# A change to a kernel

A Trainium2 kernel in raw Bass. Each change is traced through the code before it is run; then its result is given, and at the end why.

## The inputs

From the reference program:

~~~python
kernel_name = 'mk_xattn_ffn_d1_seqx_r4_4ec89c'
~~~

The reference program's inputs, by name, type and shape:

~~~text
x: float32 [16, 128, 256]
ctx_1024: float32 [16, 128, 256]
L0_xattn_q_w: float32 [256, 256]
L0_xattn_k_w: float32 [256, 256]
L0_xattn_norm_w: float32 [256]
L0_xattn_gate_w: float32 [256, 256]
L0_xattn_gate_b: float32 [256]
L0_ffn_combine_weights: float32 [2048, 8]
L0_ffn_top_idx: int32 [512, 8]
L0_ffn_W1: float32 [8, 256, 1024]
L0_ffn_b1: float32 [8, 1024]
L0_ffn_W2: float32 [8, 1024, 256]
L0_ffn_b2: float32 [8, 256]
~~~

## The kernel

This version passes the check below. Parts that the changes do not touch are left out, as marked.

~~~python
import concourse.bass as bass
from concourse import mybir
from contextlib import ExitStack
def build_xattn_moe(nc, x_in, ctx_in, q_w, k_w, norm_w, gate_w, gate_b, comb_w, top_idx, W1, b1, W2, b2, out):
    F32, F32R, BF16, I32, U32 = (mybir.dt.float32, mybir.dt.float32r, mybir.dt.bfloat16,
                                 mybir.dt.int32, mybir.dt.uint32)
    ALU, ACT = mybir.AluOpType, mybir.ActivationFunctionType
    ds = bass.ds
    P = 128
    NB, S, H = x_in.shape
    N = NB * S
    KH = H // P
    NPAIR = NB // 2
    SCALE = float(H) ** -0.5
    C, NE = top_idx.shape
    FF = W1.shape[2]
    NF = FF // P
    NT = C // P
    ROW = H + NE
    LN_EPS, RMS_EPS = 1e-5, 1e-6
    PIECE = 512
    W1C = KH * FF
    WC = W1C + NF * H
    IDX_PARTS = 4
    NCH = 4
    CH = WC // NCH
    DUP = 1024.0
# ... lines 28 to 30 left out
    with ctx:
        def sb(name, shape, dt=F32):
            return ctx.enter_context(nc.sbuf_tensor(name, shape, dt))
        def sem(name):
            return ctx.enter_context(nc.semaphore(name))
        rows_dram = nc.dram_tensor("token_rows", [N, ROW], F32, kind="Internal").ap()
        ident = sb("ident", [P, P])
        causal = sb("causal", [P, 2 * S])
# ... lines 39 to 49 stand in the diff
        idx_rows = sb("idx_rows", [P, C * NE], I32)
        x3 = x_all[:, :].rearrange("p (b h) -> p b h", h=H)
        bn6 = sb("bn6", [P, NB, 6])
        mv = sb("mv", [P, NB, 2])
        pow_in = sb("pow_in", [P, 2, NB])
        pow_out = sb("pow_out", [P, 2, NB])
        half_neg = sb("half_neg", [P, 2, NB])
        rms_t = sb("rms_t", [P, NB])
        rms = sb("rms", [P, NB])
        h = sb("h", [P, 2, 2, H])
        hn_cnat = sb("hn_cnat", [P, 2, 2 * 2 * H])
        normed = sb("normed", [P, 2, 2, H])
# ... lines 62 to 72 stand in the diff
        xn2 = sb("xn2", [P, 2, 2, H])
        mx = sb("mx", [P, 2])
        neg_mx = sb("neg_mx", [P, 2])
# ... lines 76 to 82 left out
        w_raw = sb("w_raw", [P, WC])
        w_hi = sb("w_hi", [P, 2, WC], F32R)
        w_lo = sb("w_lo", [P, 2, WC], F32R)
        x_hi = sb("x_hi", [P, 2, KH, C], F32R)
        x_lo = sb("x_lo", [P, 2, KH, C], F32R)
        g_hi = sb("g_hi", [P, 2, C], F32R)
        g_lo = sb("g_lo", [P, 2, C], F32R)
        seen = sb("seen", [P, NT, C], BF16)
        junk = sb("junk", [P, C], BF16)
        total = sb("total", [P, NT])
        factor = sb("factor", [P, NT])
        skip_f = sb("skip_f", [P, NT])
        gidx = sb("gidx", [P, 2, NT], I32)
        sidx = sb("sidx", [P, NT], I32)
        xg = x_all[:, 0:2 * NT * ROW].rearrange("p (s t r) -> p s t r", s=2, t=NT)
        accg = x_all[:, 2 * NT * ROW:2 * NT * ROW + NT * H].rearrange("p (t h) -> p t h", h=H)
        b2_bc = hn_cnat[:, :, :].rearrange("p a c -> p (a c)")
        g32 = keysT[:, :, :, :].rearrange("p f k c -> p f (k c)")
        newrow = h[:, :, :, :].rearrange("p s b h -> p (s b) h")
        banks = [ctx.enter_context(nc.psum_tensor(f"bank{i}", [P, 512], F32)) for i in range(8)]
        ps_hnT = banks[0][:, :].rearrange("p (k b t) -> p k b t", k=KH, b=2)
        ps_cT = banks[1][:, :].rearrange("p (k b t) -> p k b t", k=KH, b=2)
        ps_q = banks[2][:, :].rearrange("p (k t) -> p k t", k=KH)
        ps_log = [banks[3][:, 0:2 * S], banks[4][:, 0:2 * S]]
        ps_gate = banks[5][:, :].rearrange("p (b t) -> p b t", b=2)
        ps_pT = banks[6][:, :].rearrange("p (b j s) -> p b j s", b=2, j=2)
# ... lines 109 to 111 left out
        ps_down = [b[:, 0:H] for b in banks[4:8]]
# ... lines 113 to 116 left out
        bc_in = sem("broadcasts_loaded")
        bias_in = sem("bias_loaded")
        b2_in = sem("b2_loaded")
        idx_in = sem("idx_loaded")
        idxrows_in = sem("idx_rows_loaded")
        comb_in = sem("combine_copied")
        w_in = [sem(f"w_chunk_loaded{c}") for c in range(NCH)]
        consts = sem("pool_constants")
        ident_rdy = sem("ident_ready")
# ... lines 126 to 131 stand in the diff
        x_steps = sem("x_stats_steps")
        h_rdy = sem("h_ready")
        hn_rdy = sem("hn_ready")
# ... lines 135 to 141 stand in the diff
        q_ev = sem("qT_ready")
        log_mm = sem("logits_product")
        log_rdy = sem("masked_logits_max")
        neg_rdy = sem("neg_max_ready")
        exp_rdy = sem("exp_done")
        pT_mm = sem("probs_transposed")
        pT_ev = sem("probsT_ready")
        gate_mm = sem("gate_product")
        gate_rdy = sem("gate_logit_ready")
        tanh_rdy = sem("tanh_done")
        pv_mm = sem("values_product")
# ... lines 153 to 155 left out
        mix_rdy = sem("mixed_ready")
# ... lines 157 to 160 left out
        rstd_rdy = sem("x2_rstd_ready")
        shift_rdy = sem("x2_shift_ready")
        xn_rdy = sem("xn2_ready")
# ... lines 164 to 169 stand in the diff
        first_rows_in = [sem(f"first_rows_gathered{t}") for t in range(NT)]
        acc_in = sem("sums_gathered")
        scat = sem("sums_scattered")
# ... lines 173 to 187 left out
        def take_waits(eng):
            eng.sem_inc(waits_taken, 1)
        def each_item(eng, body):
            body(0, 0, 0)
            with eng.Fori(0, 3) as i:
# ... lines 193 to 198 stand in the diff
            return isinstance(item, int) and item == 7
        def w_chunk(e, c):
            if c < KH:
                return W1[ds(e, 1), c * P:(c + 1) * P, :].rearrange("e p f -> p (e f)")
            t = NF // (NCH - KH)
            return W2[ds(e, 1), (c - KH) * t * P:(c - KH + 1) * t * P, :].rearrange("e (f p) d -> p (e f) d", p=P)
        def w_chunk_dst(c):
            dst = w_raw[:, c * CH:(c + 1) * CH]
            return dst if c < KH else dst.rearrange("p (f d) -> p f d", d=H)
        @block.sync
        def _(sp):
            x_v = x_in.rearrange("b s h -> s b h")
            c_v = ctx_in.rearrange("b s h -> s b h")
            def row_broadcast(dst, vec):
                n = vec.shape[0]
                return sp.dma_start(dst, vec.rearrange("(a h) -> a h", a=1).broadcast_to([P, n]))
            def load_x(g, b0, b1_):
                sp.dma_start(x3[:, b0:b1_, :], x_v[:, b0:b1_, :]).then_inc(x_in_s[g], 16)
            def load_ctx(p):
                sp.dma_start(cnat[:, p % 2, :, :], c_v[:, 2 * p:2 * p + 2, :]).then_inc(c_in_s[p % 2], 16)
            def load_weight(n, w, loaded):
                sp.dma_start(wts[:, n, :, :], w.rearrange("(k p) h -> p k h", p=P)).then_inc(loaded, 16)
# ... lines 221 to 224 left out
            for n in range(2):
                row_broadcast(norm_w_bc[:, n * H:(n + 1) * H], norm_w).then_inc(bc_in, 16)
            sp.dma_start(norm_wT[:, :], norm_w.rearrange("(k p) -> p k", p=P), allow_slow_non_contiguous=True)\
                .then_inc(bc_in, 16)
            load_ctx(0)
            load_weight(2, gate_w, gatew_in)
            row_broadcast(gate_b_bc[:, :], gate_b).then_inc(bc_in, 16)
            load_x(2, 4, 10)
            load_ctx(1)
            load_x(3, 10, NB)
            for c in range(NCH):
                sp.dma_start(w_chunk_dst(c), w_chunk(0, c)).then_inc(w_in[c], 16)
            sp.dma_start(bias_rows[:, :], b1.rearrange("e (f p) -> (e f) p", p=P)).then_inc(bias_in, 16)
            sp.dma_start(idx_all[:, :, :], top_idx.rearrange("(p t) e -> p t e", t=NT)).then_inc(idx_in, 16)
            sp.dma_start(rows_dram[:, H:ROW], comb_w).then_inc(comb_in, 16)
            out_v = out.rearrange("b s h -> s b h")
            rows_v = rows_dram.rearrange("(b s) r -> s b r", s=S)
            for p in range(1, NPAIR + 1):
                if p + 1 < NPAIR:
                    sp.wait_ge(pv_mm, p)
                    load_ctx(p + 1)
                r = p - 1
                sp.wait_ge(x2_rdy, r + 1)
                sp.dma_start(out_v[:, 2 * r:2 * r + 2, :], x2[:, r % 2, :, :]).then_inc(x2_out[r % 2], 16)
                sp.wait_ge(xn_rdy, 2 * r + 2)
                sp.dma_start(rows_v[:, 2 * r:2 * r + 2, 0:H], xn2[:, r % 2, :, :]).then_inc(xn_out[r % 2], 16)
                if p <= IDX_PARTS:
                    n = C * NE // IDX_PARTS
                    row_broadcast(idx_rows[:, r * n:(r + 1) * n], top_idx.rearrange("c e -> (c e)")[r * n:(r + 1) * n])\
                        .then_inc(idxrows_in, 16)
                if r == NPAIR - 1:
# ... lines 256 to 268 stand in the diff
            g = nc.gpsimd
            g.memset(junk[:, :], 0.0).then_inc(warm_rdy, 1)
            g.memset(ident[:, :], 0.0).then_inc(consts, 1)
            g.memset(half_neg[:, :, :], -0.5).then_inc(consts, 1)
            g.memset(causal[:, :], 0.0).then_inc(consts, 1)
            g.memset(seen[:, :, :], 1.0).then_inc(consts, 1)
            pool.wait_ge(consts, 4)
            g.affine_select(out=ident[:, :], in_=ident[:, :], compare_op=ALU.not_equal, fill=1.0, base=0,
                            pattern=[[-1, P]], channel_multiplier=1).then_inc(ident_rdy, 1)
            g.affine_select(out=causal[:, 0:S], in_=causal[:, 0:S], compare_op=ALU.is_ge, fill=MASKED, base=0,
                            pattern=[[-1, S]], channel_multiplier=1).then_inc(ident_rdy, 1)
            def x_powers(b0, b1_, n):
                pool.wait_ge(st_x, n)
                g.tensor_tensor(pow_out[:, :, b0:b1_], pow_in[:, :, b0:b1_], half_neg[:, :, b0:b1_], ALU.pow)\
                    .then_inc(pow_rdy, 1)
            def normed_rows(p, s):
                pool.wait_ge(hn_rdy, 2 * p + 2)
                g.tensor_tensor(normed[:, s, :, :].rearrange("p b h -> p (b h)"),
                                hn[:, s, :, :].rearrange("p b h -> p (b h)"), norm_w_bc[:, :], ALU.mult)\
                    .then_inc(n_rdy, 1)
            x_powers(0, 2, 1)
            x_powers(2, 4, 2)
            pool.wait_ge(bc_in, 64)
            normed_rows(0, 0)
# ... lines 293 to 317 stand in the diff
                take_waits(pool)
                for t in range(NT):
# ... lines 320 to 333 left out
            for s in range(2):
                pool.wait_ge(xn_out[s], 16 * (NPAIR // 2) + 16)
                pool.wait_ge(x2_out[s], 16 * (NPAIR // 2) + 16)
# ... lines 337 to 340 left out
            def expert(e, s, use):
                if not is_last(e):
                    pool.wait_ge(gidx_rdy, e + 2)
                    gather_rows(1 - s)
                if not is_first(e):
# ... lines 346 to 348 left out
            each_item(pool, expert)
# ... lines 350 to 352 left out
        def _(act):
            a = nc.scalar
            for s in range(2):
# ... lines 356 to 384 stand in the diff
                for b in range(2):
                    a.activation(xn2[:, s, b, :], x2[:, s, b, :], ACT.Identity, bias=shift2[:, s, b:b + 1],
                                 scale=rstd2[:, s, b:b + 1]).then_inc(xn_rdy, 1)
            def expert0_hi(p):
                col = ds(p * PIECE, PIECE)
                a.copy(w_hi[:, 0, col], w_raw[:, col]).then_inc(whi_rdy, 1)
            def attention(p, s, use):
                for b in range(2):
# ... lines 393 to 416 stand in the diff
            a.copy(biasT[:, :], banks[0][:, 0:NE * NF]).then_inc(setup_ev, 1)
            def x_hi_part(e, s):
                for k in range(KH):
                    act.wait_ge(xT_mm, KH * e + k + 1)
                    a.copy(x_hi[:, s, k, :], ps_xT[k][:, :]).then_inc(xhi_rdy, 1)
            x_hi_part(0, 0)
            def expert(e, s, use):
                for f in range(NF):
                    act.wait_ge(up_mm, NF * e + f + 1)
                    bias = biasT[:, ds(e * NF + f, 1)]
                    a.activation(g32[:, f % 2, :], ps_up[f % 2][:, :], ACT.Gelu_apprx_tanh, bias=bias)
                    a.activation(g_hi[:, f % 2, :], ps_up[f % 2][:, :], ACT.Gelu_apprx_tanh, bias=bias)\
                        .then_inc(g_rdy, 1)
                    if not is_last(e):
                        if f % 2 == 0:
                            act.wait_ge(w_in[f // 2], 16 * e + 32)
                        col = slice(f * PIECE, (f + 1) * PIECE)
                        a.copy(w_hi[:, 1 - s, col], w_raw[:, col]).then_inc(whi_rdy, 1)
                        if f == 4:
                            x_hi_part(e + 1, 1 - s)
            each_item(act, expert)
        @block.vector
        def _(dve):
            v = nc.vector
            steps = [0]
            def x_stats(b0, b1_, group):
                dve.wait_ge(x_in_s[group], 16)
                for b in range(b0, b1_):
                    v.bn_stats(bn6[:, b, :], x3[:, b, :]).then_inc(x_steps, 1)
                steps[0] += b1_ - b0
                dve.wait_ge(x_steps, steps[0])
                for b in range(b0, b1_):
                    v.bn_aggr(mv[:, b, :], bn6[:, b, :]).then_inc(x_steps, 1)
                steps[0] += b1_ - b0
            def x_variances(b0, b1_):
                dve.wait_ge(x_steps, steps[0])
                v.tensor_scalar(pow_in[:, 0, b0:b1_], mv[:, b0:b1_, 1], LN_EPS, None, ALU.add)
                v.tensor_scalar(pow_in[:, 1, b0:b1_], mv[:, b0:b1_, 1], 1.0 + RMS_EPS, LN_EPS * RMS_EPS,
                                ALU.mult, ALU.add).then_inc(st_x, 1)
            def x_rms(b0, b1_, n):
                dve.wait_ge(pow_rdy, n)
                v.tensor_tensor(rms_t[:, b0:b1_], pow_in[:, 1, b0:b1_], pow_out[:, 1, b0:b1_], ALU.mult)\
# ... lines 459 to 461 left out
                v.tensor_tensor(rms[:, b0:b1_], rms_t[:, b0:b1_], pow_out[:, 0, b0:b1_], ALU.mult)\
# ... lines 463 to 465 left out
            def hn_rows(p, s):
                for b in range(2):
                    v.tensor_scalar(hn[:, s, b, :], x_all[:, ds((2 * p + b) * H, H)], mvf[:, ds(4 * p + 2 * b, 1)],
                                    pow_out[:, 1, ds(2 * p + b, 1)], ALU.subtract, ALU.mult).then_inc(hn_rdy, 1)
            def h_rows(p, s, reused=True):
                if reused:
                    dve.wait_ge(xh_rdy, p - 1)
                    dve.wait_ge(diff_rdy, 2 * p - 2)
# ... lines 474 to 479 stand in the diff
            hn_rows(0, 0)
# ... lines 481 to 486 stand in the diff
            x_rms(0, 4, 2)
# ... lines 488 to 494 stand in the diff
                        dve.wait_ge(pv_mm, p + 1)
                        dve.wait_ge(ri_rdy, p + 1)
                    v.scalar_tensor_tensor(diff[:, b, :], ps_pv[:, b, :], rinv[:, b:b + 1], h[:, s, b, :],
                                           ALU.mult, ALU.subtract).then_inc(diff_rdy, 1)
            def mix(p):
# ... lines 500 to 506 stand in the diff
                dve.wait_ge(x2_out[s], 16 * use + 16)
                v.scalar_tensor_tensor(x2[:, s, :, :].rearrange("p b h -> p (b h)"),
                                       diff[:, :, :].rearrange("p b h -> p (b h)"), 0.5, x_plus_h[:, s, :],
                                       ALU.mult, ALU.add).then_inc(x2_rdy, 1)
            def stats2(p, s):
                dve.wait_ge(x2_rdy, p + 1)
                for b in range(2):
                    v.bn_stats(bn6b[:, b, :], x2[:, s, b, :]).then_inc(st2, 1)
            def aggr2(p, s):
# ... lines 516 to 520 left out
                v.tensor_scalar(var_eps[:, s, :], mv2[:, s, :, 1], LN_EPS, None, ALU.add).then_inc(ve_rdy, 1)
            def shift(r, s):
# ... lines 523 to 539 stand in the diff
                    dve.wait_ge(log_mm, 2 * p + b + 1)
                    take_waits(dve)
                    v.tensor_tensor_reduce(out=probs[:, b, :], in0=ps_log[b], in1=causal[:, :], scale=1.0,
                                           scalar=-3.0e38, op0=ALU.add, op1=ALU.max, accum_out=mx[:, b:b + 1])\
                        .then_inc(log_rdy, 1)
                for b in range(2):
                    dve.wait_ge(log_rdy, 2 * p + b + 1)
                    v.tensor_scalar(neg_mx[:, b:b + 1], mx[:, b:b + 1], -SCALE, None, ALU.mult).then_inc(neg_rdy, 1)
# ... lines 548 to 556 stand in the diff
                else:
                    dve.wait_ge(mix_rdy, p)
# ... lines 559 to 564 stand in the diff
                    aggr2(p - 1, 1 - s)
                    if not is_last(p):
# ... lines 567 to 580 stand in the diff
            last_s = (NPAIR - 1) % 2
            def last_pair_diff(b):
                v.scalar_tensor_tensor(diff[:, b, :], ps_pv[:, b, :], rinv[:, b:b + 1], h[:, last_s, b, :],
                                       ALU.mult, ALU.subtract).then_inc(last_steps, 1)
            dve.wait_ge(mix_rdy, NPAIR - 1)
            dve.wait_ge(ri_rdy, NPAIR)
            dve.wait_ge(pv_mm, NPAIR)
            last_pair_diff(0)
            last_pair_diff(1)
            shift(NPAIR - 2, 1 - last_s)
            dve.wait_ge(tanh_rdy, NPAIR)
            for b in range(2):
                dve.wait_ge(last_steps, b + 1)
                v.scalar_tensor_tensor(diff[:, b, :], gate_t[:, b * H:(b + 1) * H], 1.0, diff[:, b, :],
                                       ALU.add, ALU.mult).then_inc(last_steps, 1)
            dve.wait_ge(xh_rdy, NPAIR)
            dve.wait_ge(x2_out[last_s], 16 * (NPAIR // 2))
            for b in range(2):
                dve.wait_ge(last_steps, b + 3)
                x2_half = v.scalar_tensor_tensor(x2[:, last_s, b, :], diff[:, b, :], 0.5,
                                                 x_plus_h[:, last_s, b * H:(b + 1) * H], ALU.mult, ALU.add)
                x2_half.then_inc(last_steps if b == 0 else x2_rdy, 1)
            for b in range(2):
                if b == 0:
                    dve.wait_ge(last_steps, 5)
                else:
                    dve.wait_ge(x2_rdy, NPAIR)
# ... lines 608 to 614 stand in the diff
                    v.tensor_tensor(x_lo[:, s, k, :], ps_xT[k][:, :], x_hi[:, s, k, :].bitcast(F32), ALU.subtract)\
                        .then_inc(xlo_rdy, 1)
            def add_bias(e, tiles):
                dve.wait_ge(acc_in, 16 * NT * (e + 1))
                dve.wait_ge(fac_rdy, e + 1)
                for t in tiles:
                    v.scalar_tensor_tensor(accg[:, t, :], b2_bc[:, ds(e * H, H)], factor[:, t:t + 1], accg[:, t, :],
                                           ALU.mult, ALU.add).then_inc(accb_rdy, 1)
            def new_sums(e):
                dve.wait_ge(accb_rdy, NT * e + NT)
                for t in range(NT):
                    dve.wait_ge(out_mm, NT * e + t + 1)
                    v.scalar_tensor_tensor(newrow[:, t, :], ps_down[t], factor[:, t:t + 1],
                                           accg[:, t, :], ALU.mult, ALU.add).then_inc(new_rdy, 1)
            TOTALS_AT = (1, 2, 3, 4)
            rows_by_expert = idx_rows[:, :].rearrange("p (c e) -> p e c", e=NE)
            def slot_total(e, t):
                v.scalar_tensor_tensor(junk[:, :], rows_by_expert[:, ds(e, 1), :].rearrange("p a c -> p (a c)"),
                                       idx_f[:, ds(t * NE + e, 1)], seen[:, t, :], ALU.is_equal, ALU.mult,
                                       accum_out=total[:, t:t + 1]).then_inc(tot_rdy, 1)
            x_lo_part(0, 0)
            def expert(e, s, use):
                if not is_last(e):
                    if not is_first(e):
                        dve.wait_ge(acc_in, 16 * NT * e)
                    v.tensor_copy(gidx[:, 1 - s, :], idx_all[:, :, ds(e + 1, 1)].rearrange("p t a -> p (t a)"))\
                        .then_inc(gidx_rdy, 1)
                for f in range(NF):
                    dve.wait_ge(g_rdy, NF * e + f + 1)
                    v.tensor_tensor(g_lo[:, f % 2, :], g32[:, f % 2, :], g_hi[:, f % 2, :].bitcast(F32), ALU.subtract)\
                        .then_inc(glo_rdy, 1)
                    if f == 0 and not is_first(e):
                        new_sums(e - 1)
                    if not is_last(e):
                        col = slice(f * PIECE, (f + 1) * PIECE)
                        dve.wait_ge(whi_rdy, 8 * e + 8 + f + 1)
                        v.tensor_tensor(w_lo[:, 1 - s, col], w_raw[:, col], w_hi[:, 1 - s, col].bitcast(F32),
                                        ALU.subtract).then_inc(wlo_rdy, 1)
                        if f == 5:
                            x_lo_part(e + 1, 1 - s)
                    if f in TOTALS_AT:
                        n = TOTALS_AT.index(f)
                        if is_first(e) and n == 0:
                            dve.wait_ge(idxrows_in, 16 * IDX_PARTS)
                            dve.wait_ge(idx_rdy, 1)
                            dve.wait_ge(consts, 4 + NT)
                        if not is_first(e):
                            dve.wait_ge(tot_rdy, NT * e + n)
                        elif n:
                            dve.wait_ge(tot_rdy, n)
                        slot_total(e, n)
                    if f == 6:
                        dve.wait_ge(tot_rdy, NT * e + NT)
                        v.tensor_tensor(factor[:, :], total[:, :],
                                        xg[:, s, :, ds(e + H, 1)].rearrange("p t a -> p (t a)"), ALU.mult)\
                            .then_inc(fac_rdy, 1)
                        v.tensor_scalar(skip_f[:, :], total[:, :], DUP, SKIP, ALU.is_ge, ALU.mult).then_inc(skip_rdy, 1)
                        dve.wait_ge(skip_rdy, e + 1)
                        if not is_first(e):
                            dve.wait_ge(scat, 16 * NT * e)
                        v.tensor_tensor(sidx[:, :], skip_f[:, :],
                                        idx_f[:, :].rearrange("p (t e) -> p t e", e=NE)[:, :, ds(e, 1)]
                                        .rearrange("p t a -> p (t a)"), ALU.add).then_inc(sidx_rdy, 1)
                        if is_first(e):
                            dve.wait_ge(b2_in, 16)
                        add_bias(e, range(NT) if is_last(e) else range(NT // 2))
                    if f == NF - 1 and not is_last(e):
                        add_bias(e, range(NT // 2, NT))
            each_item(dve, expert)
# ... lines 684 to 686 left out
        def _(pe):
            t_ = nc.tensor
            def keep_warm(n):
                for _ in range(n):
                    t_.matmul(banks[7][:, :], junk[:, 0:P], junk[:, :], start=True, stop=True)
# ... lines 692 to 695 left out
            def M_rows(m):
                for k in range(KH):
                    last = t_.matmul(ps_log[m], wts[:, 0, k, m * P:(m + 1) * P], wts[:, 1, k, :],
                                     start=(k == 0), stop=(k == KH - 1))
                last.then_inc(setup_mm, 1)
# ... lines 701 to 735 stand in the diff
                for b in range(2):
                    if not is_first(p):
                        pe.wait_ge(log_rdy, 2 * p - 1 + b)
                    for k in range(KH):
# ... lines 740 to 765 stand in the diff
                    pe.wait_ge(diff_rdy, 2 * p)
                for b in range(2):
                    for j in range(2):
                        values = normed if j == 0 else cnat
# ... lines 770 to 782 stand in the diff
                for k in range(KH):
# ... lines 784 to 794 stand in the diff
                        pe.wait_ge(xhi_rdy, KH * e + k + 1)
                        t_.matmul(dst, w_hi[:, s, c], x_hi[:, s, k, :], start=(k == 0), stop=False)
                        t_.matmul(dst, w_lo[:, s, c], x_hi[:, s, k, :], start=False, stop=False)
                    for k in range(KH):
                        pe.wait_ge(xlo_rdy, KH * e + k + 1)
                        last = t_.matmul(dst, w_hi[:, s, k * FF:k * FF + P], x_lo[:, s, k, :], start=False,
                                         stop=(k == KH - 1))
                    last.then_inc(up_mm, 1)
                    return
                for k in range(KH):
                    c = slice(k * FF + f * P, k * FF + (f + 1) * P)
                    last = three_passes(ps_up[f % 2][:, :], w_hi[:, s, c], w_lo[:, s, c], x_hi[:, s, k, :],
                                        x_lo[:, s, k, :], k == 0, k == KH - 1)
# ... lines 808 to 814 stand in the diff
                        pe.wait_ge(new_rdy, NT * e - NT + t + 1)
                    g = slice(t * P, (t + 1) * P)
                    c = slice(W1C + f * H, W1C + (f + 1) * H)
                    last = three_passes(ps_down[t], g_hi[:, f % 2, g], g_lo[:, f % 2, g], w_hi[:, s, c],
                                        w_lo[:, s, c], f == 0, f == NF - 1)
                    if f == NF - 1:
                        last.then_inc(out_mm, 1)
            for s in range(2):
                pe.wait_ge(xn_out[s], 16 * (NPAIR // 2) + 16)
            keep_warm(8)
            for t in range(NT):
                pe.wait_ge(first_rows_in[t], 16)
                for k in range(KH):
                    last = t_.transpose(ps_xT[k][:, t * P:(t + 1) * P], xg[:, 0, t, k * P:(k + 1) * P], ident[:, :])
                    if t == NT - 1:
                        last.then_inc(xT_mm, 1)
                if t < NT - 1:
                    keep_warm(2)
            def expert(e, s, use):
                up(e, s, 0)
                if not is_first(e):
# ... lines 836 to 838 left out
                for f in range(2, NF):
                    if f == 4 and not is_last(e):
                        rows_transposed(e + 1, 1 - s, use + 1)
                    up(e, s, f)
                    down(e, s, f - 1)
            each_item(pe, expert)
# ... lines 845 to 862 left out
~~~

## The check

Each version is built for the chip and then run in the instruction-level simulator with its race detector on. The run must end, and the outputs must be finite and agree with the reference within bounds. A version can fail by a data race, a semaphore race, a deadlock, NaN or inf, wrong values, a read of memory that it has not written, or a refusal by the build. The simulator fills memory that was never written with NaN and refuses most reads of bytes that still belong to an earlier tile.

## Change 1, to the kernel above

~~~diff
--- before.py
+++ after.py
@@ -39,11 +39,17 @@
         norm_w_bc = sb("norm_w_bc", [P, 2 * H])
         norm_wT = sb("norm_wT", [P, KH])
         gate_b_bc = sb("gate_b_bc", [P, H])
-        Mqk = sb("Mqk", [P, KH, H])
-        gateT = sb("gateT", [P, KH, H])
+        M_hi = sb("M_hi", [P, KH, H], F32R)
+        M_lo = sb("M_lo", [P, KH, H], F32R)
+        gateT_hi = sb("gateT_hi", [P, KH, H], F32R)
+        gateT_lo = sb("gateT_lo", [P, KH, H], F32R)
         bias_rows = sb("bias_rows", [NE * NF, P])
         biasT = sb("biasT", [P, NE * NF])
-        wts = sb("wts", [P, 3, KH, H])
+        setup_or_probs = sb("setup_or_probs", [P, 3, KH * H])
+        wts = setup_or_probs[:, :, :].rearrange("p n (k h) -> p n k h", k=KH)
+        gate_t = setup_or_probs[:, 0, :]
+        probs = setup_or_probs[:, 1, :].rearrange("p (b c) -> p b c", b=2)
+        probsT = setup_or_probs[:, 2, :].rearrange("p (b j c) -> p b j c", b=2, j=2)
         x_all = sb("x_all", [P, NB * H])
         idx_all = sb("idx_all", [P, NT, NE], I32)
         idx_f = sb("idx_f", [P, NT * NE])
@@ -62,11 +68,9 @@
         hn = hn_cnat[:, 0, :].rearrange("p (s b h) -> p s b h", s=2, b=2)
         cnat = hn_cnat[:, 1, :].rearrange("p (s b h) -> p s b h", s=2, b=2)
         keysT = sb("keysT", [P, 2, KH, 2 * S])
-        hnT = sb("hnT", [P, 2, KH, 2 * S])
+        hnT_hi = sb("hnT_hi", [P, 2, KH, 2 * S], F32R)
+        hnT_lo = sb("hnT_lo", [P, 2, KH, 2 * S], F32R)
         qT = sb("qT", [P, KH, 2 * S])
-        probs = sb("probs", [P, 2, 2 * S])
-        probsT = sb("probsT", [P, 2, 2, S])
-        gate_t = sb("gate_t", [P, 2 * H])
         diff = sb("diff", [P, 2, H])
         x_plus_h = sb("x_plus_h", [P, 2, 2 * H])
         x2 = sb("x2", [P, 2, 2, H])
@@ -126,6 +130,7 @@
         warm_rdy = sem("warm_up_operand_ready")
         setup_mm = sem("setup_products")
         setup_ev = sem("setup_evacuated")
+        setup_lo = sem("setup_low_parts")
         idx_rdy = sem("idx_float_ready")
         st_x = sem("x_stats")
         pow_rdy = sem("x_pow_done")
@@ -135,7 +140,8 @@
         n_rdy = sem("normed_ready")
         hnT_mm = sem("hn_transposed")
         cT_mm = sem("context_transposed")
-        hnT_ev = sem("hnT_ready")
+        hnT_ev = sem("hnT_high_part")
+        hnT_lo_rdy = sem("hnT_low_part")
         nT_ev = sem("normedT_ready")
         cT_ev = sem("contextT_ready")
         q_mm = sem("query_product")
@@ -164,6 +170,7 @@
         x2_out = [sem(f"x2_stored{s}") for s in range(2)]
         xn_out = [sem(f"xn2_stored{s}") for s in range(2)]
         whi_rdy = sem("w_hi_ready")
+        wlo0_rdy = sem("expert0_w_lo_ready")
         wlo_rdy = sem("w_lo_ready")
         gidx_rdy = sem("gather_idx_ready")
         xg_in = [sem(f"rows_gathered{s}") for s in range(2)]
@@ -193,6 +200,16 @@
                 body(2 * i + 1, 1, i)
                 body(2 * i + 2, 0, i + 1)
             body(7, 1, 3)
+        def each_pair(eng, body):
+            body(0, 0, 0)
+            with eng.Fori(0, 2) as i:
+                body(2 * i + 1, 1, i)
+                body(2 * i + 2, 0, i + 1)
+            body(5, 1, 2)
+            body(6, 0, 3)
+            body(7, 1, 3)
+        def has_second_next(pair):
+            return not isinstance(pair, int) or pair + 2 < NPAIR
         def is_first(item):
             return isinstance(item, int) and item == 0
         def is_last(item):
@@ -256,13 +273,13 @@
                     for t in range(NT):
                         sp.wait_ge(first_rows_in[t], 16)
                 if r % 2 == 1:
-                    sp.wait_ge(wlo_rdy, r + 1)
+                    sp.wait_ge(wlo0_rdy, r + 1)
                     sp.dma_start(w_chunk_dst(r // 2), w_chunk(1, r // 2)).then_inc(w_in[r // 2], 16)
             sp.wait_ge(pv_mm, NPAIR)
             row_broadcast(b2_bc, b2.rearrange("e h -> (e h)")).then_inc(b2_in, 16)
             with sp.Fori(2, NE) as e:
                 for c in range(NCH):
-                    sp.wait_ge(wlo_rdy, 8 * e - 8 + 2 * c + 2)
+                    sp.wait_ge(wlo_rdy, 8 * e - 16 + 2 * c + 2)
                     sp.dma_start(w_chunk_dst(c), w_chunk(e, c)).then_inc(w_in[c], 16)
         @block.gpsimd
         def _(pool):
@@ -293,25 +310,34 @@
             def rstd(r, s):
                 pool.wait_ge(ve_rdy, r + 1)
                 g.tensor_tensor(rstd2[:, s, :], var_eps[:, s, :], half_neg[:, 0, 0:2], ALU.pow).then_inc(rstd_rdy, 1)
+            def expert0_lo(p):
+                pool.wait_ge(whi_rdy, p + 1)
+                col = ds(p * PIECE, PIECE)
+                g.tensor_tensor(w_lo[:, 0, col], w_raw[:, col], w_hi[:, 0, col].bitcast(F32), ALU.subtract)\
+                    .then_inc(wlo0_rdy, 1)
             def attention(p, s, use):
                 pool.wait_ge(h_rdy, 2 * p + 2)
                 g.tensor_tensor(x_plus_h[:, s, :], x_all[:, ds(p * (2 * H), 2 * H)],
                                 h[:, s, :, :].rearrange("p b h -> p (b h)"), ALU.add).then_inc(xh_rdy, 1)
+                if is_first(p):
+                    x_powers(4, 10, 3)
                 if not is_last(p):
                     if not is_first(p):
                         pool.wait_ge(pv_mm, p)
                         take_waits(pool)
                     normed_rows(p + 1, 1 - s)
                 if is_first(p):
-                    x_powers(4, 10, 3)
                     x_powers(10, NB, 4)
                     for t in range(NT):
                         g.affine_select(out=seen[:, t, :], in_=seen[:, t, :], compare_op=ALU.is_ge, fill=DUP, base=-t,
                                         pattern=[[1, C]], channel_multiplier=-NT).then_inc(consts, 1)
                 else:
                     rstd(p - 1, 1 - s)
-            each_item(pool, attention)
+                if not is_last(p):
+                    expert0_lo(p)
+            each_pair(pool, attention)
             rstd(7, 1)
+            expert0_lo(7)
             idx = bass.IndirectOffsetOnAxis
             flat = out.rearrange("b s h -> (b s) h")
             def gather_rows(s):
@@ -356,29 +382,32 @@
                 act.sem_inc(x2_out[s], 16)
                 act.sem_inc(xn_out[s], 16)
             def normed_transposed(p):
-                act.wait_ge(hnT_mm, p + 1)
                 for k in range(KH):
                     a.activation(keysT[:, :, k, 0:S], ps_hnT[:, k, :, :], ACT.Copy, scale=norm_wT[:, k:k + 1])\
                         .then_inc(nT_ev, 1)
             def hn_transposed(p, s):
-                a.copy(hnT[:, s, :, :], ps_hnT.rearrange("p k b t -> p k (b t)")).then_inc(hnT_ev, 1)
+                act.wait_ge(hnT_mm, p + 1)
+                a.copy(hnT_hi[:, s, :, :], ps_hnT.rearrange("p k b t -> p k (b t)")).then_inc(hnT_ev, 1)
             def query(p):
                 act.wait_ge(q_mm, p + 1)
                 a.copy(qT[:, :, :], ps_q).then_inc(q_ev, 1)
             def context_transposed(p):
                 act.wait_ge(cT_mm, p + 1)
                 a.copy(keysT[:, :, :, S:2 * S].rearrange("p b k t -> p k b t"), ps_cT).then_inc(cT_ev, 1)
-            act.wait_ge(setup_mm, 1)
-            a.copy(Mqk[:, 0, :], ps_log[0]).then_inc(setup_ev, 1)
+            def M_high(m):
+                act.wait_ge(setup_mm, m + 1)
+                a.activation(M_hi[:, m, :], ps_log[m], ACT.Copy, scale=norm_wT[:, m:m + 1]).then_inc(setup_ev, 1)
             act.wait_ge(bc_in, 64)
+            M_high(0)
+            hn_transposed(0, 0)
+            M_high(1)
             normed_transposed(0)
-            act.wait_ge(setup_mm, 2)
-            a.copy(Mqk[:, 1, :], ps_log[1]).then_inc(setup_ev, 1)
-            hn_transposed(0, 0)
             query(0)
             context_transposed(0)
             act.wait_ge(setup_mm, 3)
-            a.copy(gateT[:, :, :], ps_gate).then_inc(setup_ev, 1)
+            a.copy(gateT_hi[:, :, :], ps_gate).then_inc(setup_ev, 1)
+            hn_transposed(1, 1)
+            normed_transposed(1)
             def normalised_x2(r, s, use):
                 act.wait_ge(xn_out[s], 16 * use + 16)
                 act.wait_ge(shift_rdy, r + 1)
@@ -393,24 +422,25 @@
                     act.wait_ge(neg_rdy, 2 * p + b + 1)
                     a.activation(probs[:, b, :], probs[:, b, :], ACT.Exp, bias=neg_mx[:, b:b + 1], scale=SCALE,
                                  accum_out=rsum[:, b:b + 1]).then_inc(exp_rdy, 1)
+                if has_second_next(p):
+                    hn_transposed(p + 2, s)
+                act.wait_ge(pT_mm, p + 1)
+                a.copy(probsT, ps_pT).then_inc(pT_ev, 1)
+                if has_second_next(p):
+                    normed_transposed(p + 2)
+                act.wait_ge(gate_rdy, 2 * p + 2)
+                a.activation(gate_t, gate_t, ACT.Tanh, scale=0.5).then_inc(tanh_rdy, 1)
                 if not is_last(p):
-                    normed_transposed(p + 1)
-                    hn_transposed(p + 1, 1 - s)
-                act.wait_ge(pT_mm, p + 1)
-                a.copy(probsT[:, :, :, :], ps_pT).then_inc(pT_ev, 1)
+                    query(p + 1)
+                    context_transposed(p + 1)
                 if is_first(p):
                     for c in range(NCH):
                         act.wait_ge(w_in[c], 16)
                 if not is_last(p):
                     expert0_hi(p)
-                act.wait_ge(gate_rdy, 2 * p + 2)
-                a.activation(gate_t[:, :], gate_t[:, :], ACT.Tanh, scale=0.5).then_inc(tanh_rdy, 1)
-                if not is_last(p):
-                    query(p + 1)
-                    context_transposed(p + 1)
                 if not is_first(p):
                     normalised_x2(p - 1, 1 - s, use if s == 1 else use - 1)
-            each_item(act, attention)
+            each_pair(act, attention)
             normalised_x2(7, 1, 3)
             expert0_hi(NPAIR - 1)
             act.wait_ge(setup_mm, 4)
@@ -474,6 +504,14 @@
                 for b in range(2):
                     v.tensor_scalar(h[:, s, b, :], x_all[:, ds((2 * p + b) * H, H)], mvf[:, ds(4 * p + 2 * b, 1)],
                                     pow_out[:, 0, ds(2 * p + b, 1)], ALU.subtract, ALU.mult).then_inc(h_rdy, 1)
+            def M_low(m):
+                dve.wait_ge(setup_ev, m + 1)
+                v.scalar_tensor_tensor(M_lo[:, m, :], ps_log[m], norm_wT[:, m:m + 1], M_hi[:, m, :].bitcast(F32),
+                                       ALU.mult, ALU.subtract).then_inc(setup_lo, 1)
+            def hnT_low(p, s):
+                dve.wait_ge(nT_ev, 2 * p + 2)
+                v.tensor_tensor(hnT_lo[:, s, :, :], ps_hnT.rearrange("p k b t -> p k (b t)"),
+                                hnT_hi[:, s, :, :].bitcast(F32), ALU.subtract).then_inc(hnT_lo_rdy, 1)
             x_stats(0, 2, 0)
             x_variances(0, 2)
             dve.wait_ge(pow_rdy, 1)
@@ -481,6 +519,10 @@
             x_stats(2, 4, 1)
             x_variances(2, 4)
             h_rows(0, 0, False)
+            dve.wait_ge(bc_in, 64)
+            M_low(0)
+            M_low(1)
+            hnT_low(0, 0)
             dve.wait_ge(pow_rdy, 2)
             hn_rows(1, 1)
             h_rows(1, 1, False)
@@ -488,7 +530,9 @@
             x_stats(4, 10, 2)
             x_variances(4, 10)
             dve.wait_ge(ident_rdy, 2)
-            dve.wait_ge(bc_in, 64)
+            dve.wait_ge(setup_ev, 3)
+            v.tensor_tensor(gateT_lo[:, :, :], ps_gate, gateT_hi[:, :, :].bitcast(F32), ALU.subtract)\
+                .then_inc(setup_lo, 1)
             def finish_diff(p, s):
                 for b in range(2):
                     if b == 0:
@@ -500,7 +544,7 @@
                 dve.wait_ge(tanh_rdy, p + 1)
                 dve.wait_ge(diff_rdy, 2 * p + 2)
                 d = diff[:, :, :].rearrange("p b h -> p (b h)")
-                v.scalar_tensor_tensor(d, gate_t[:, :], 1.0, d, ALU.add, ALU.mult).then_inc(mix_rdy, 1)
+                v.scalar_tensor_tensor(d, gate_t, 1.0, d, ALU.add, ALU.mult).then_inc(mix_rdy, 1)
             def residual(p, s, use):
                 dve.wait_ge(mix_rdy, p + 1)
                 dve.wait_ge(xh_rdy, p + 1)
@@ -523,17 +567,12 @@
                 dve.wait_ge(rstd_rdy, r + 1)
                 v.scalar_tensor_tensor(shift2[:, s, :], mv2[:, s, :, 0], -1.0, rstd2[:, s, :], ALU.mult, ALU.mult)\
                     .then_inc(shift_rdy, 1)
-            def expert0_lo(p):
-                dve.wait_ge(whi_rdy, p + 1)
-                col = ds(p * PIECE, PIECE)
-                v.tensor_tensor(w_lo[:, 0, col], w_raw[:, col], w_hi[:, 0, col].bitcast(F32), ALU.subtract)\
-                    .then_inc(wlo_rdy, 1)
             def attention(p, s, use):
                 last_use = use if s == 1 else use - 1
                 if not is_first(p):
-                    if not is_last(p):
-                        dve.wait_ge(n_rdy, p)
-                        hn_rows(p + 1, 1 - s)
+                    if has_second_next(p):
+                        dve.wait_ge(n_rdy, p + 1)
+                        hn_rows(p + 2, s)
                     finish_diff(p - 1, 1 - s)
                     dve.wait_ge(pT_mm, p)
                 for b in range(2):
@@ -548,9 +587,11 @@
                 if not is_first(p):
                     mix(p - 1)
                     residual(p - 1, 1 - s, last_use)
-                    stats2(p - 1, 1 - s)
                 else:
-                    x_stats(10, NB, 3)
+                    dve.wait_ge(n_rdy, 1)
+                    dve.wait_ge(pow_rdy, 3)
+                    hn_rows(2, 0)
+                    hnT_low(1, 1)
                 dve.wait_ge(gate_mm, p + 1)
                 if is_first(p):
                     dve.wait_ge(x_steps, steps[0])
@@ -559,6 +600,12 @@
                 for b in range(2):
                     v.scalar_tensor_tensor(gate_t[:, b * H:(b + 1) * H], ps_gate[:, b, :], rms[:, ds(2 * p + b, 1)],
                                            gate_b_bc[:, :], ALU.mult, ALU.add).then_inc(gate_rdy, 1)
+                if is_first(p):
+                    x_stats(10, NB, 3)
+                else:
+                    stats2(p - 1, 1 - s)
+                if has_second_next(p):
+                    hnT_low(p + 2, s)
                 if is_first(p):
                     x_variances(10, NB)
                 else:
@@ -567,14 +614,12 @@
                         h_rows(p + 1, 1 - s)
                 dve.wait_ge(exp_rdy, 2 * p + 2)
                 v.reciprocal(rinv[:, :], rsum[:, :]).then_inc(ri_rdy, 1)
-                if not is_last(p):
-                    expert0_lo(p)
                 if is_first(p):
                     x_rms(4, NB, 4)
                     dve.wait_ge(x_steps, steps[0])
                 elif not is_last(p):
                     shift(p - 1, 1 - s)
-            each_item(dve, attention)
+            each_pair(dve, attention)
             dve.wait_ge(idx_in, 16)
             v.tensor_copy(idx_f[:, :], idx_all[:, :, :].rearrange("p t e -> p (t e)")).then_inc(idx_rdy, 1)
             v.tensor_copy(gidx[:, 0, :], idx_all[:, :, 0]).then_inc(gidx_rdy, 1)
@@ -608,7 +653,6 @@
                 v.bn_stats(bn6b[:, b, :], x2[:, last_s, b, :]).then_inc(st2, 1)
             aggr2(NPAIR - 1, last_s)
             shift(NPAIR - 1, last_s)
-            expert0_lo(NPAIR - 1)
             def x_lo_part(e, s):
                 for k in range(KH):
                     dve.wait_ge(xhi_rdy, KH * e + k + 1)
@@ -701,35 +745,41 @@
             def hn_transposes(p, s):
                 pe.wait_ge(hn_rdy, 2 * p + 2)
                 if not is_first(p):
-                    pe.wait_ge(hnT_ev, p)
+                    pe.wait_ge(hnT_lo_rdy, p)
                 for k in range(KH):
                     for b in range(2):
                         last = t_.transpose(ps_hnT[:, k, b, :], hn[:, s, b, k * P:(k + 1) * P], ident[:, :])
                 last.then_inc(hnT_mm, 1)
+            def three_passes(dst, lhs_hi, lhs_lo, rhs_hi, rhs_lo, first, last_one):
+                t_.matmul(dst, lhs_hi, rhs_hi, start=first, stop=False)
+                t_.matmul(dst, lhs_hi, rhs_lo, start=False, stop=False)
+                return t_.matmul(dst, lhs_lo, rhs_hi, start=False, stop=last_one)
             def context_transposes(p, s, use):
                 pe.wait_ge(c_in_s[s], 16 * use + 16)
                 for k in range(KH):
                     for b in range(2):
                         last = t_.transpose(ps_cT[:, k, b, :], cnat[:, s, b, k * P:(k + 1) * P], ident[:, :])
                 last.then_inc(cT_mm, 1)
-            def query(p):
-                pe.wait_ge(nT_ev, 2 * p + 2)
+            def query(p, s):
+                pe.wait_ge(hnT_lo_rdy, p + 1)
                 for m in range(KH):
+                    c = slice(m * P, (m + 1) * P)
                     for k in range(KH):
-                        last = t_.matmul(ps_q[:, m, :].rearrange("p (b t) -> p b t", b=2), Mqk[:, k, m * P:(m + 1) * P],
-                                         keysT[:, :, k, 0:S], start=(k == 0), stop=(k == KH - 1))
+                        last = three_passes(ps_q[:, m, :], M_hi[:, k, c], M_lo[:, k, c], hnT_hi[:, s, k, :],
+                                            hnT_lo[:, s, k, :], k == 0, k == KH - 1)
                 last.then_inc(q_mm, 1)
             M_rows(0)
             hn_transposes(0, 0)
             M_rows(1)
-            pe.wait_ge(setup_ev, 2)
-            query(0)
+            pe.wait_ge(setup_lo, 2)
+            query(0, 0)
             context_transposes(0, 0, 0)
             pe.wait_ge(gatew_in, 16)
             for k in range(KH):
                 for o in range(KH):
                     last = t_.transpose(ps_gate[:, k, o * P:(o + 1) * P], wts[:, 2, o, k * P:(k + 1) * P], ident[:, :])
             last.then_inc(setup_mm, 1)
+            hn_transposes(1, 1)
             def attention(p, s, use):
                 pe.wait_ge(q_ev, p + 1)
                 pe.wait_ge(cT_ev, p + 1)
@@ -740,26 +790,27 @@
                         last = t_.matmul(ps_log[b], qT[:, k, b * S:(b + 1) * S], keysT[:, b, k, :],
                                          start=(k == 0), stop=(k == KH - 1))
                     last.then_inc(log_mm, 1)
-                if not is_last(p):
-                    hn_transposes(p + 1, 1 - s)
-                pe.wait_ge(hnT_ev, p + 1)
                 if is_first(p):
-                    pe.wait_ge(setup_ev, 3)
+                    pe.wait_ge(setup_lo, 3)
                 else:
                     pe.wait_ge(gate_rdy, 2 * p)
                 for b in range(2):
+                    c = slice(b * S, (b + 1) * S)
                     for k in range(KH):
-                        last = t_.matmul(ps_gate[:, b, :], hnT[:, s, k, b * S:(b + 1) * S], gateT[:, k, :],
-                                         start=(k == 0), stop=(k == KH - 1))
+                        last = three_passes(ps_gate[:, b, :], hnT_hi[:, s, k, c], hnT_lo[:, s, k, c],
+                                            gateT_hi[:, k, :], gateT_lo[:, k, :], k == 0, k == KH - 1)
                 last.then_inc(gate_mm, 1)
+                if has_second_next(p):
+                    hn_transposes(p + 2, s)
+                if not is_last(p):
+                    context_transposes(p + 1, 1 - s, use if s == 0 else use + 1)
                 pe.wait_ge(exp_rdy, 2 * p + 2)
                 for b in range(2):
                     for j in range(2):
                         last = t_.transpose(ps_pT[:, b, j, :], probs[:, b, j * S:(j + 1) * S], ident[:, :])
                 last.then_inc(pT_mm, 1)
                 if not is_last(p):
-                    query(p + 1)
-                    context_transposes(p + 1, 1 - s, use if s == 0 else use + 1)
+                    query(p + 1, 1 - s)
                 pe.wait_ge(pT_ev, p + 1)
                 pe.wait_ge(n_rdy, p + 1)
                 if not is_first(p):
@@ -770,13 +821,9 @@
                         last = t_.matmul(ps_pv[:, b, :], probsT[:, b, j, :], values[:, s, b, :],
                                          start=(j == 0), stop=(j == 1))
                 last.then_inc(pv_mm, 1)
-            each_item(pe, attention)
+            each_pair(pe, attention)
             pe.wait_ge(bias_in, 16)
             t_.transpose(banks[0][:, 0:NE * NF], bias_rows[:, :], ident[0:NE * NF, 0:NE * NF]).then_inc(setup_mm, 1)
-            def three_passes(dst, lhs_hi, lhs_lo, rhs_hi, rhs_lo, first, last_one):
-                t_.matmul(dst, lhs_hi, rhs_hi, start=first, stop=False)
-                t_.matmul(dst, lhs_hi, rhs_lo, start=False, stop=False)
-                return t_.matmul(dst, lhs_lo, rhs_hi, start=False, stop=last_one)
             def rows_transposed(e, s, rounds):
                 pe.wait_ge(xg_in[s], 16 * NT * rounds)
                 pe.wait_ge(xlo_rdy, KH * e)
@@ -784,11 +831,16 @@
                     for t in range(NT):
                         last = t_.transpose(ps_xT[k][:, t * P:(t + 1) * P], xg[:, s, t, k * P:(k + 1) * P], ident[:, :])
                     last.then_inc(xT_mm, 1)
+            def w_lo_wait(e, pieces):
+                if is_first(e):
+                    pe.wait_ge(wlo0_rdy, pieces)
+                else:
+                    pe.wait_ge(wlo_rdy, 8 * e - 8 + pieces)
             def up(e, s, f):
                 if not (is_first(e) and f < 2):
                     pe.wait_ge(g_rdy, NF * e + f - 1)
                 if f == 0:
-                    pe.wait_ge(wlo_rdy, 8 * e + 4)
+                    w_lo_wait(e, 4)
                     dst = ps_up[0][:, :]
                     for k in range(KH):
                         c = slice(k * FF, k * FF + P)
@@ -808,7 +860,7 @@
                 last.then_inc(up_mm, 1)
             def down(e, s, f):
                 if f == 0:
-                    pe.wait_ge(wlo_rdy, 8 * e + 8)
+                    w_lo_wait(e, 8)
                 pe.wait_ge(glo_rdy, NF * e + f + 1)
                 for t in range(NT):
                     if f == 0 and not is_first(e):
~~~

### Trace

**Step 1. The hunks, in order.**
- Line 39: `Mqk` and `gateT` become F32R hi/lo pairs. `wts`, `gate_t`, `probs` and `probsT` share `setup_or_probs`.
- Line 62: `hnT` becomes `hnT_hi`/`hnT_lo`, and the separate `probs`, `probsT`, `gate_t` go.
- Lines 126, 135, 164: new semaphores `setup_lo`, `hnT_lo_rdy`, `wlo0_rdy`.
- Line 193: `each_pair`, `has_second_next`.
- Line 256: SP waits on `wlo0_rdy`; later `wlo_rdy` counts drop by 8.
- Line 293: Pool gains `expert0_lo`, and `x_powers(4, 10, 3)` moves earlier.
- Lines 356 and 393: ACT scales M by `norm_wT`. `hn_transposed` and `normed_transposed` run two pairs ahead, writing `hnT_hi` and `keysT`.
- Lines 474 to 608: DVE gains `M_low`, `hnT_low`, `gateT_lo`; `hn_rows` runs two ahead; `expert0_lo` leaves.
- Lines 701 to 808: PE runs three-pass query and gate, transposes hn two ahead, and uses `w_lo_wait`.

**Step 2. Sizes.** The code's uses give H=256, S=128, KH=2, NB=16, NF=8, C=512, NT=4, NE=8, WC=4096. Bytes per partition:
- ident to `gate_b_bc`: 4616. Four M/gate halves: 8192. Bias: 768. `setup_or_probs`: 6144. `x_all`: 16384. idx pair: 256. `idx_rows`: 16384. Statistics: 1024.
- h, `hn_cnat`, normed, `keysT`: 20480. hnT halves: 8192. qT, diff, `x_plus_h`, x2, xn2: 16384. mx pair: 16.
- w buffers: 81920. x pair: 16384. g pair: 8192. seen and junk: 5120. Small ones: 96.

The sum is 210552. The Trainium skill gives about 208 KiB usable, so about 2,300 bytes remain for lines 76 to 82, which are left out. Net growth is 8192 − 6144 = 2048. The printed part fits; the hidden part cannot be summed.

**Step 3. Does the alias destroy weights too early?** `probs` (wts 1) is first written by DVE after `dve.wait_ge(log_mm, 2 * p + b + 1)`. `gate_t` (wts 0) is written after `gate_mm` 1, and `probsT` (wts 2) after `pT_mm` 1. All three PE products follow `M_rows` and the gate transposes, and the skill says matmuls complete in program order. The `log_mm` wait closes the earliest reuse.

**Step 4. Setup products.** `setup_ev` counts 1 and 2 from `M_high`, then 3 from `gateT_hi`. `M_low(m)` waits for m+1, then reads bank 3 or 4. PE waits `setup_lo` 2 before the query and 3 before overwriting bank 5. M's partition is the contracted hidden index, so scaling it by `norm_wT` while using unnormed hn gives the same query. New vector and scalar operands are fp32 or F32R in SBUF, with one PSUM tensor each, which is legal.

**Step 5. Can the setup lock?** PE: `M_rows(0)`, hn transposes 0, `M_rows(1)`, wait `setup_lo` 2. ACT needs `setup_mm` 1, `hnT_mm` 1, `setup_mm` 2, all posted by then. DVE then runs `M_low` twice and `hnT_low(0, 0)` after `nT_ev` 2. PE runs query 0, cT 0, the gate transposes, then hn transposes 1 after `hn_rdy` 4 and `hnT_lo_rdy` 1. ACT posts `q_ev` 1, `cT_ev` 1, `setup_ev` 3, and takes `hnT_mm` 2. Every wait has an earlier producer.

**Step 6. `normed_transposed(1)` in ACT's setup.** It writes `keysT[:, :, k, 0:S]`. The tensor is `[P, 2, KH, 2 * S]`. Is the dimension of size 2 a pair slot? The source `ps_hnT[:, k, :, :]` has dims (b, t), and logits read `keysT[:, b, k, :]`, so it is the batch inside a pair. There is one buffer for all pairs.

Pair 0's logits read it in PE `attention(0)`, after only `q_ev` 1 and `cT_ev` 1. ACT posts both before `hn_transposed(1, 1)` and `normed_transposed(1)`. The only wait before ACT's new write is `act.wait_ge(hnT_mm, p + 1)` at 2, which PE posts from `hn_transposes(1, 1)`, before the logits.

**Step 7. Does any other chain order them?** Read before write would need ACT to wait for `log_mm` or something derived from it. Its first such wait is `neg_rdy` 1, inside `attention(0)`, after the write. Write before read would need PE to wait for `nT_ev` 4 or `hnT_lo_rdy` 2. The latter is first waited in `hn_transposes(2, 0)`, issued after the logits and the gate. DVE's `hnT_low(1, 1)` waits `nT_ev` 4 but gates nothing ahead of those logits. The accesses are unordered: ACT writes the normed half while PE may read it. Previously `normed_transposed(p + 1)` stood after the `neg_rdy` waits of pair p, which covered the read.

**Step 8. Middle trip.** In ACT `attention(0)`, `normed_transposed(2)` follows `pT_mm` 1 and precedes `query(1)`, which posts `q_ev` 2. PE's logits of pair 1 wait for `q_ev` 2, so they read pair 2's normed keys beside pair 1's context. The same holds for p=3, with pair 4's keys replacing those needed there. For p=7 there is no `normed_transposed(8)`, yet pair 6's logits already used pair 7's keys. This part is ordered and simply wrong, and comes later than step 6.

**Step 9. hn buffers.** `hn_rows(p + 2, s)` waits `n_rdy` p+1 for Pool's read, and DVE's earlier `hnT_low(p)` implies the transposes read hn. PE overwrites bank 0 after `hnT_lo_rdy` p+2 for pair p+2. `hnT_hi` slot s is rewritten after `hnT_mm` p+3, posted behind `gate_mm` p+1's matmuls and query p. DVE writes `hnT_lo` after `nT_ev`, later still.

**Step 10. Expert weights and loops.** `wlo0_rdy` reaches 8. SP's `8 * e - 16` at e=2, c=0 waits for 2, matching DVE's expert 0 output for expert 1; PE's `8 * e - 8 + pieces` fits too. Pool's `expert0_lo(p)` waits `whi_rdy` p+1. `each_pair` visits 0; 1,2; 3,4; 5,6,7 with uses 0; 0,1; 1,2; 2,3,3, matching the slots. `x_powers(4, 10, 3)` needs `st_x` 3, posted before DVE's attention, so `pow_rdy` 3 arrives.

**Step 11. Weighing.** No build refusal or lock appears in the printed lines. The unordered ACT write and PE read of `keysT` around pair 0's logits exist on every schedule and come first. The wrong keys from pair 1 onward follow. The forecast is a race report on `keysT`.

Verdict before the run: it fails with a data race (chance of passing: 3 in 100).

### Result

The version failed with a data race.

~~~text
RaceCondition: Single-core race (core 0)
WRITE(keysT) without proper synchronization with prior op READ(keysT) which is PE instruction #43, but this WRITE is only synchronized with PE instructions through #42.
Prior Instruction I-2113 :  PE Matmult wait:S[contextT_ready]>=1 out=[dt.float32@bank3_set:[[512, 128], [1, 256]]] in=[dt.float32@keysT_set:[[1024, 128], [1, 256]], dt.float32@qT_set:[[512, 128], [1, 128]]] start_tensor_calc=True stop_tensor_calc=False tile_size=(128, 128) tile_position=(0, 0) 
Current Instruction I-569 : ACT Activation out=[dt.float32@keysT_set:[[1024, 128], [512, 2], [1, 128]]] in=[dt.float32@bank0_set:[[512, 128], [1, 256]], 0, dt.float32@norm_wT_set:[[2, 128], [1, 1]], 0] func=ActivationFunctionType.Copy  update:S[normedT_ready]++1
~~~

## Trying a fix

Steps 6 and 7 found this race: prior I-2113 is PE's pair-0 logits matmul reading `keysT`, and current I-569 is `normed_transposed(1)` writing its normed half, synchronized only through PE #42. Step 8's wrong keys share the single buffer; both need writes one pair ahead, after the logits.

~~~diff
--- before.py
+++ after.py
@@ -408,5 +408,4 @@
             a.copy(gateT_hi[:, :, :], ps_gate).then_inc(setup_ev, 1)
             hn_transposed(1, 1)
-            normed_transposed(1)
             def normalised_x2(r, s, use):
                 act.wait_ge(xn_out[s], 16 * use + 16)
@@ -423,10 +422,10 @@
                     a.activation(probs[:, b, :], probs[:, b, :], ACT.Exp, bias=neg_mx[:, b:b + 1], scale=SCALE,
                                  accum_out=rsum[:, b:b + 1]).then_inc(exp_rdy, 1)
+                if not is_last(p):
+                    normed_transposed(p + 1)
                 if has_second_next(p):
                     hn_transposed(p + 2, s)
                 act.wait_ge(pT_mm, p + 1)
                 a.copy(probsT, ps_pT).then_inc(pT_ev, 1)
-                if has_second_next(p):
-                    normed_transposed(p + 2)
                 act.wait_ge(gate_rdy, 2 * p + 2)
                 a.activation(gate_t, gate_t, ACT.Tanh, scale=0.5).then_inc(tanh_rdy, 1)
@@ -592,5 +591,6 @@
                     dve.wait_ge(pow_rdy, 3)
                     hn_rows(2, 0)
-                    hnT_low(1, 1)
+                if not is_last(p):
+                    hnT_low(p + 1, 1 - s)
                 dve.wait_ge(gate_mm, p + 1)
                 if is_first(p):
@@ -605,6 +605,4 @@
                 else:
                     stats2(p - 1, 1 - s)
-                if has_second_next(p):
-                    hnT_low(p + 2, s)
                 if is_first(p):
                     x_variances(10, NB)
~~~

Each `keysT` write now follows both `neg_rdy` waits, hence both logits reads, and `q_ev` p+2 publishes the normed half. `hnT_low(p + 1, 1 - s)` gets `nT_ev` 2p+4 before DVE waits for `gate_mm`, so `hn_transposes(p + 2, s)` gets `hnT_lo_rdy` p+2 without a cycle. High parts stay two pairs ahead and SBUF use is unchanged. A fault in Pool's F32R output or hidden lines could still surface, but the printed counts close. Chance of passing: 86 in 100.

The patched version passed the check.

The run confirms the new order in the simulator; the patched version was not run on a chip. This is a cure: each later pair's normed keys are written after the previous logits and before the logits that need them. It gives up the two-pair lead of `normed_transposed` and `hnT_low`. "Each `keysT` write now follows both `neg_rdy` waits" is false for pair 0's setup writes, which precede them. No hunk was tested alone.

## Why change 1 failed

When the last reader of a one-slot buffer runs on another engine than the writer, the buffer may be refilled only behind a wait that follows from that reader. The rule comes from the message, and the Trainium skill agrees that engines run in parallel and only semaphores order them. In the passing kernel `normed_transposed(p + 1)` stood after the `neg_rdy` waits of pair p, which follow from `log_mm`. On a chip the results would be wrong too: besides the race, pair 1's logits would read pair 2's normed keys by the code's own order (not run).

The trace in hindsight. The forecast was right, and steps 6 and 7 decided it. Step 6 has one false phrase, "The only wait before ACT's new write": `setup_mm` 3, `q_mm` 1 and `cT_mm` 1 are waited for earlier too, though all are also posted before the logits. The byte sum 210552 and growth 2048 recount correctly. Step 2 could not see lines 76 to 82; that the failing version reached the simulator shows that the build had room. Step 8's second fault is real in the printed code (not run alone). Step 11's "from pair 1 onward" is too wide: pairs 1 to 6 get wrong keys, while pair 7's logits read pair 7's own, since no later pair overwrites them. The patched version removes it without more space, since pair p + 1's normed keys are written after pair p's logits and pair p + 2's only after pair p + 1's.

To carry over. When a producer is moved from one item ahead to two, check every buffer it writes, not only those given new slots. With or without a slot per item in flight, each refill needs an order after the last reader of that slot's old contents, which across engines means a wait derived from that reader.
